# A change to a kernel

A Trainium2 kernel in raw Bass. Each change is traced through the code before it is run; then its result is given, and at the end why.

## The inputs

From the reference program:

~~~python
kernel_name = 'mk_decoder_preln_d4_seqx_r8_79ee2e'
~~~

The reference program's inputs, by name, type and shape:

~~~text
x: float32 [16, 128, 256]
ctx_1024: float32 [16, 128, 128]
fside_BxSx2_0: float32 [16, 128, 2]
mask_BxS2_bf1: bool [16, 128]
L0_attn_q_w: float32 [256, 256]
L0_attn_q_b: float32 [256]
L0_attn_k_w: float32 [256, 256]
L0_attn_k_b: float32 [256]
L0_attn_v_w: float32 [256, 256]
L0_attn_v_b: float32 [256]
L0_attn_o_w: float32 [256, 256]
L0_attn_o_b: float32 [256]
L0_xattn_Wq: float32 [256, 256]
L0_xattn_Wkv: float32 [128, 512]
L0_xattn_Wout: float32 [256, 256]
L0_xattn_bout: float32 [256]
L0_ffn_lut: float32 [16]
L0_ffn_gate_idx: int32 [688, 256]
L0_ffn_up_idx: int32 [688, 256]
L0_ffn_down_idx: int32 [256, 688]
L1_attn_Wq: float32 [256, 256]
L1_attn_bq: float32 [256]
L1_attn_Wk: float32 [256, 64]
L1_attn_bk: float32 [64]
L1_attn_Wv: float32 [256, 64]
L1_attn_bv: float32 [64]
L1_attn_Wo: float32 [64, 256]
L1_attn_bo: float32 [256]
L1_xattn_Wq: float32 [256, 2048]
L1_xattn_Wk: float32 [128, 1024]
L1_xattn_Wv: float32 [128, 1024]
L1_xattn_Wo: float32 [2048, 256]
L1_ffn_router_w: float32 [32, 256]
L1_ffn_e_bias: float32 [32]
L1_ffn_W_gate: float32 [32, 256, 128]
L1_ffn_W_up: float32 [32, 256, 128]
L1_ffn_W_down: float32 [32, 128, 256]
L1_ffn_shared_gate: float32 [256, 256]
L1_ffn_shared_up: float32 [256, 256]
L1_ffn_shared_down: float32 [256, 256]
L2_attn_Wq: float32 [256, 256]
L2_attn_bq: float32 [256]
L2_attn_Wk: float32 [64, 256]
L2_attn_bk: float32 [64]
L2_attn_Wv: float32 [64, 256]
L2_attn_bv: float32 [64]
L2_attn_Wo: float32 [256, 256]
L2_attn_bo: float32 [256]
L2_attn_q_gain: float32 [16]
L2_xattn_Wq: float32 [256, 256]
L2_xattn_bq: float32 [256]
L2_xattn_Wk: float32 [128, 256]
L2_xattn_bk: float32 [256]
L2_xattn_Wv: float32 [128, 256]
L2_xattn_bv: float32 [256]
L2_xattn_Wkv_dca: float32 [128, 512]
L2_xattn_bkv_dca: float32 [512]
L2_xattn_qn_w: float32 [16]
L2_xattn_qn_b: float32 [16]
L2_xattn_kn_w: float32 [16]
L2_xattn_kn_b: float32 [16]
L2_xattn_kn_dca_w: float32 [16]
L2_xattn_kn_dca_b: float32 [16]
L2_xattn_Wo: float32 [256, 256]
L2_xattn_bo: float32 [256]
L2_ffn_w_router: float32 [256, 8]
L2_ffn_w1: float32 [8, 256, 176]
L2_ffn_w2: float32 [8, 176, 256]
L2_ffn_w3: float32 [8, 256, 176]
L2_ffn_ws1: float32 [256, 352]
L2_ffn_ws2: float32 [352, 256]
L2_ffn_ws3: float32 [256, 352]
L3_attn_w_qkv: float32 [6144, 256]
L3_attn_w_out: float32 [256, 2048]
L3_xattn_Wq: float32 [256, 2048]
L3_xattn_Wk: float32 [128, 2048]
L3_xattn_Wv: float32 [128, 2048]
L3_xattn_Wo: float32 [2048, 256]
L3_xattn_gq: float32 [128]
L3_xattn_gk: float32 [128]
L3_ffn_router_weight: float32 [16, 256]
L3_ffn_e_bias: float32 [16]
L3_ffn_w_up: float32 [16, 256, 128]
L3_ffn_w_down: float32 [16, 128, 256]
L3_ffn_shared_up: float32 [256, 512]
L3_ffn_shared_down: float32 [512, 256]
~~~

## The kernel

This version passes the check below. Parts that the changes do not touch are left out, as marked.

~~~python
from contextlib import ExitStack
import numpy as np
import concourse.bass as bass
from concourse import mybir
ALU = mybir.AluOpType
ACT = mybir.ActivationFunctionType
AX = mybir.AxisListType
F32 = mybir.dt.float32
BF16 = mybir.dt.bfloat16
F16 = mybir.dt.float16
I32 = mybir.dt.int32
P = 128
NB = 16
D = 256
# ... lines 15 to 22 left out
W_SCALE = 256.0
# ... lines 24 to 38 left out
    def sb(self, name, shape, dtype=F32):
        return self.stack.enter_context(self.nc.sbuf_tensor(f"{self.name}_{name}", shape, dtype))
# ... lines 41 to 50 left out
class Core:
    def __init__(self, nc, ctx, consts):
        self.nc = nc
        sb = lambda n, s, d=F32: ctx.enter_context(nc.sbuf_tensor(n, s, d))
# ... lines 55 to 63 left out
        self.bank = [ctx.enter_context(nc.psum_tensor(f"bank{i}", [P, 512], F32)) for i in range(8)]
# ... lines 65 to 79 left out
class SplitWeights:
# ... lines 81 to 97 left out
    def split(self, pool, k):
# ... lines 99 to 161 left out
def ffn_layer(nc, core, name, w_in, w_down, width, act, router=None, per=1, split_ahead=()):
# ... lines 163 to 167 left out
    with Layer(nc, name) as L:
        sb, sem = L.sb, L.sem
# ... lines 170 to 209 left out
        with nc.Block() as block:
# ... lines 211 to 309 left out
            def _(pool):
# ... lines 311 to 315 left out
                def split(n, i, u):
# ... lines 317 to 454 left out
            r["bias"] = L.sb("bias", [P, experts])
# ... lines 456 to 556 left out
def placed_experts_layer(nc, core, name, w_in, w_down, placed, experts, capacity, tables):
    G = 4
    K_UP, K_DOWN = 1, 2
    with Layer(nc, name) as L:
        sb, sem = L.sb, L.sem
# ... lines 562 to 576 left out
        back = sb("back", [capacity, G, NB * P], F16)
# ... lines 578 to 600 left out
        with nc.Block() as block:
# ... lines 602 to 620 left out
            def _(pe):
# ... lines 622 to 669 left out
                def slot(e, j, i):
                    if returns(e, j):
                        give_back(e)
                    new, mid, end = (item(e, k) for k in (0, K_UP, K_DOWN))
# ... lines 674 to 683 left out
            def _(dve):
# ... lines 685 to 721 left out
                def slot(e, j, i):
                    new, mid, end = (item(e, k) for k in (-1, K_UP, K_DOWN))
# ... lines 724 to 733 left out
            def _(act):
# ... lines 735 to 753 left out
                def slot(e, j, i):
# ... lines 755 to 759 left out
                    new, mid, end = (item(e, k) for k in (0, K_UP, K_DOWN))
# ... lines 761 to 782 left out
class Norm:
# ... lines 784 to 815 left out
    def normalise(self, dve, b):
        dve.wait_ge(self.rstd_ready, b + 1)
        dve.wait_ge(self.turned, nth(b - 1))
        self.nc.vector.tensor_scalar(self.xn[:, :], pick(self.core.x[:, :, :], b), self.mv[0][:, 0:1],
                                     self.rstd[:, 0:1], ALU.subtract, ALU.mult).then_inc(self.xn_ready, 1)
# ... lines 821 to 827 left out
    def keep(self, act, b, u, users):
# ... lines 829 to 831 left out
        if self.halves:
# ... lines 833 to 837 left out
            self.nc.scalar.copy(self.xnT[u][0][:, :, :], self.whole[:, :, :]).then_inc(self.hi_kept, 1)
# ... lines 839 to 841 left out
    def second_half(self, pool, b, u):
        pool.wait_ge(self.hi_kept, b + 1)
        self.nc.gpsimd.tensor_tensor(self.xnT[u][1][:, :, :], self.whole[:, :, :], self.xnT[u][0][:, :, :],
                                     ALU.subtract).then_inc(self.split, 1)
def wide_attention_layer(nc, core, name, weights, kv_heads, prep, scale, ctxT=None,
                         tables=None, mask=None):
    HC = 4
    NC = 4
    KC = kv_heads // NC
    K_PROJ, K_S, K_E, K_P, K_O = NC, NC + 1, NC + 2, NC + 3, NC + 4
    wq, wk, wv, wo = weights
    with Layer(nc, name) as L:
        sb, sem = L.sb, L.sem
        b_q, b_k, b_v, b_s, b_p, b_o, b_y, b_t = core.bank
# ... lines 856 to 887 left out
        (q_made, k_made, v_made, q_parts, k_parts, sq_ready, ss_ready, rr_ready, q_ready, k_ready, q_turned, turned,
         qT_kept, kT_kept, v_kept, s_made, d_ready, e_ready, sum_ready, p_ready, p_turned, pT_kept,
         o_made, oT_kept, y_made, y_added) = (sem(n) for n in (
# ... lines 891 to 895 left out
        with nc.Block() as block:
# ... lines 897 to 919 left out
            def _(pe):
# ... lines 921 to 932 left out
                def project_out(it):
                    b, u, c, f = it
                    pe.wait_ge(oT_kept, nth(f))
# ... lines 936 to 944 left out
                def turn_q(it, after_norm):
                    b, u, c, f = it
                    pe.wait_ge(q_ready, f + 1)
                    pe.wait_ge(kT_kept, nth(f - 1))
                    if after_norm is not None:
                        pe.wait_ge(norm.kept, nth(after_norm))
                    for j in range(HC):
                        last = nc.tensor.transpose(b_t[:, P * j:P * j + P], q_tok[:, P * j:P * j + P],
                                                   core.ident[:, :])
                    last.then_inc(q_turned, 1)
                def turn_k(it):
                    b, u, c, f = it
                    pe.wait_ge(k_ready, f + 1)
                    pe.wait_ge(qT_kept, nth(f))
                    for j in range(HC):
                        last = nc.tensor.transpose(b_t[:, P * j:P * j + P], k_tok[:, P * j:P * j + P],
                                                   core.ident[:, :])
                    last.then_inc(turned, 1)
                def heads_out(it):
                    b, u, c, f = it
                    pe.wait_ge(pT_kept, nth(f))
                    pe.wait_ge(v_kept, nth(f))
                    pe.wait_ge(oT_kept, nth(f - 1))
                    for j in range(HC):
                        at = P * (j * KC // HC)
                        last = nc.tensor.matmul(b_o[:, P * j:P * j + P], v[c][:, at:at + P],
                                                pT[:, P * j:P * j + P], start=True, stop=True)
                    last.then_inc(o_made, 1)
# ... lines 973 to 988 left out
                def project_q(it):
                    b, u, c, f = it
                    if c == 0:
                        pe.wait_ge(norm.split, b + 1)
# ... lines 993 to 1036 left out
                def project_v(it):
                    b, u, c, f = it
                    w = KC * P
                    pe.wait_ge(v_kept, nth(f - 1))
# ... lines 1041 to 1070 left out
            def _(dve):
# ... lines 1072 to 1085 left out
                def residual(it):
                    b, u, c, f = it
                    dve.wait_ge(y_made, b + 1)
                    xb = pick(core.x[:, :, :], b).rearrange("p a d -> p (a d)")
                    nc.vector.scalar_tensor_tensor(xb, b_y[:, 0:D], 1.0 / W_SCALE, xb, ALU.mult, ALU.add
                                                   ).then_inc(y_added, 1)
                def keep_o(it):
                    b, u, c, f = it
                    dve.wait_ge(o_hi, f + 1)
                    nc.vector.tensor_tensor(oT[c % 2][1][:, :], b_o[:, :], oT[c % 2][0][:, :], ALU.subtract
                                            ).then_inc(oT_kept, 1)
# ... lines 1097 to 1139 left out
                def slot(b, u, c):
                    proj, sc, ex, pr, ou = (behind(b, u, c, k, NC) for k in (K_PROJ, K_S, K_E, K_P, K_O))
                    ln = behind(b, u, c, 0, NC)
# ... lines 1143 to 1170 left out
            def _(act):
# ... lines 1172 to 1175 left out
                def keep_probs(it):
# ... lines 1177 to 1179 left out
                    nc.scalar.copy(pT[:, :], b_p[:, :]).then_inc(pT_kept, 1)
                def keep_o(it):
                    b, u, c, f = it
                    act.wait_ge(o_made, nth(f))
                    nc.scalar.copy(oT[c % 2][0][:, :], b_o[:, :]).then_inc(o_hi, 1)
                def keep_q(it, made, value):
# ... lines 1186 to 1192 left out
                    else:
                        nc.scalar.copy(qT[c % 2][:, :], bank[:, :]).then_inc(qT_kept, 1)
                def keep_k(it, made):
# ... lines 1196 to 1199 left out
                    nc.scalar.copy(kT[c % 2][:, :], bank[:, 0:KC * P]).then_inc(kT_kept, 1)
                def keep_v(it):
# ... lines 1202 to 1204 left out
                    if mask is not None:
                        if c == 0:
                            act.wait_ge(mask_set, b + 1)
                        nc.scalar.activation(v[c][:, :], b_v[:, 0:KC * P], ACT.Copy,
                                             scale=mcol_b[u][:, 0:1]).then_inc(v_kept, 1)
                    else:
                        nc.scalar.activation(v[c][:, :], b_v[:, 0:KC * P], ACT.Copy, scale=1.0 / W_SCALE
                                             ).then_inc(v_kept, 1)
                def exponentials(it):
                    b, u, c, f = it
                    act.wait_ge(d_ready, nth(f))
                    act.wait_ge(p_turned, nth(f - 2))
                    nc.scalar.activation(prob[c % 2][:, :], dif[c % 2][:, :], ACT.Exp, scale=scale
                                         ).then_inc(e_ready, 1)
# ... lines 1219 to 1226 left out
                def slot(b, u, c):
# ... lines 1228 to 1243 left out
                    if c == 2 and behind(b, u, c, 0, NC):
                        norm.keep(act, b, u, ((v_made, nth(NC * (b - 2) + NC - 1)),)
                                  if not (isinstance(b, int) and b < 2) else ())
                        if ctxT is not None:
                            act.wait_ge(ctx_in[u], 16 * (b // 2 + 1))
                            nc.scalar.copy(cT16[u][0][:, :], cT[u][:, :]).then_inc(ctx_hi, 1)
# ... lines 1250 to 1292 left out
def after(eng, sem, n):
    if n > 0:
        eng.wait_ge(sem, n)
SHIFT = 64.0
def small_attention_layer(nc, core, name, weights, loaded, kind, scale, tables, ctxT=None):
    HD = {"axial": 8}.get(kind, 16)
    H = {"axial": 32, "summed": 4}.get(kind, 16)
    SLOT = 4 * HD if kind == "axial" else 64
    R = 1 if kind == "summed" else 2
    NT = 4 * R
    UB = H // NT
# ... lines 1304 to 1306 left out
    split = kind == "split"
# ... lines 1308 to 1314 left out
    F = H * HD
# ... lines 1316 to 1318 left out
    rounds = R if split else 1
    GB = R * NB
    head = lambda g, u, j: 4 * (UB * (g % R) + u) + j
# ... lines 1322 to 1329 stand in the diff
    value_of = lambda s: batch_at(s + LEAD - 1)
    rotate_of = lambda s: batch_at(s + 4)
    key_of = lambda s: batch_at(s + 3)
# ... lines 1333 to 1341 stand in the diff
        taken = []
# ... lines 1343 to 1351 left out
        b_q = b_a if ctxT is not None else b_kv
# ... lines 1353 to 1379 left out
        consts = {n: sb(f"t_{n}", shape, dt) for n, (shape, dt, _) in tables.items()}
# ... lines 1381 to 1386 left out
        if kind == "axial":
            rots = [sb(f"rot{i}", [P, D]) for i in range(2)]
            sin_t, cos_t, turns = (sb(n, [P, NB, HD]) for n in ("sin_t", "cos_t", "turns"))
            whole, angles_ready = sb("whole", [P, NB, HD], I32), sem("angles_ready")
# ... lines 1391 to 1402 stand in the diff
        if split:
# ... lines 1404 to 1406 left out
        (var_ready, rstd_ready, xn_ready, xn16_ready, xn_turned, xnT_kept, biased) = (sem(n) for n in (
            "var_ready", "rstd_ready", "xn_ready", "xn16_ready", "xn_turned", "xnT_kept", "biased"))
        (q_made, kv_made, q_read, k_read, v_kept, ss_ready, rr_ready, q_ready, k_ready, zq_ready, zk_ready) = (
            sem(n) for n in ("q_made", "kv_made", "q_read", "k_read", "v_kept", "ss_ready", "rr_ready",
# ... lines 1411 to 1414 left out
        (o_made, o_read, o_ready, o16_ready, o_turned, oT_kept, y_made, y_added) = (sem(n) for n in (
# ... lines 1416 to 1419 left out
        with nc.Block() as block:
            @block.sync
            def _(sp):
# ... lines 1423 to 1428 left out
                if ctxT is not None:
                    sp.dma_start(cT[:, :, :], ctxT.rearrange("b p t -> p b t")).then_inc(c_in, 16)
# ... lines 1431 to 1440 left out
            def _(pe):
                def turn_norm(b):
# ... lines 1443 to 1454 left out
                def project(b):
                    if b == 0:
                        pe.wait_ge(w_ready, 1)
# ... lines 1458 to 1465 stand in the diff
                                                    start=(n + k == 0), stop=(n == 2 and k == KD - 1))
                    last.then_inc(q_made, 1)
# ... lines 1468 to 1474 stand in the diff
                                                    start=(n + k == 0), stop=(n == 2 and k == parts - 1))
                    last.then_inc(kv_made, 1)
                def turn_k(b):
                    pe.wait_ge(zk_ready, b + 1)
                    after(pe, qT_kept, b if R == 2 else b - 1)
                    after(pe, q2_kept, min(R * b - 2, GB))
                    if kind == "axial":
                        after(pe, q2_also, min(R * b - 2, GB))
                    z = zk[b % NZ][:, :, :].rearrange("p (t a) w -> p t (a w)", t=NTK)
                    for t in range(NTK):
                        last = nc.tensor.transpose(turned16[0:TW, P * t:P * t + P], z[:, t, :], core.ident16[:, :])
                    last.then_inc(k_turned, 1)
                def turn_q(b):
                    pe.wait_ge(zq_ready, b + 1)
                    pe.wait_ge(kT_kept, min(b + (1 if R == 2 else 2), NB))
                    after(pe, q2_kept, min(R * b - 1, GB))
                    if kind == "axial":
                        after(pe, q2_also, min(R * b - 1, GB))
                    z = zq[b % NZ][:, :, :].rearrange("p (t a) w -> p t (a w)", t=NT)
                    for t in range(NT):
                        last = nc.tensor.transpose(turned16[0:TW, P * t:P * t + P], z[:, t, :], core.ident16[:, :])
                    last.then_inc(q_turned, 1)
# ... lines 1497 to 1520 left out
                def turn_again(g):
# ... lines 1522 to 1532 left out
                def scores_by_key(g, u):
# ... lines 1534 to 1559 left out
                def heads_out(g, u):
                    f, b = UB * g + u, g // R
                    if u == 0:
                        if g % R == 0:
                            pe.wait_ge(v_kept, b + 1)
# ... lines 1565 to 1569 left out
                    for j in range(4):
                        h = head(g, u, j)
                        at = W * (h % (H // rounds))
                        hv = W * (h // 4 if kind == "grouped" else h)
                        last = nc.tensor.matmul(b_o[:, at:at + P], pT[f % 3][:, j, :], v_all[b % NV][:, hv:hv + P],
                                                start=True, stop=True)
                    last.then_inc(o_made, 1)
# ... lines 1577 to 1585 stand in the diff
                            last = nc.tensor.transpose(a16[0:FW, at:at + P], o16[:, i, FW * k:FW * k + FW],
                                                       core.ident16[:, :])
# ... lines 1588 to 1595 stand in the diff
                                                    start=(n + k == 0), stop=(n == 2 and k == NF - 1))
                    last.then_inc(y_made, 1)
                pe.wait_ge(tables_ready, 1)
# ... lines 1599 to 1632 stand in the diff
                    nc.vector.memset(t, 0.0)
                dve.drain().then_inc(cleared, 1)
                dve.wait_ge(tables_in, 16 * sum(len(t[2]) for t in tables.values()))
                if causal:
                    nc.vector.tensor_copy(ident_b[:, :], core.ident[:, :])
                    for to, n in ((mask_b, "causal"), (maskT_b, "causalT")):
                        nc.vector.tensor_copy(to[:, :, :], consts[n][:, :].unsqueeze(1).to_broadcast([P, 4, P]))
# ... lines 1640 to 1697 left out
                def normalise(b):
                    dve.wait_ge(rstd_ready, b + 1)
                    after(dve, xn16_ready, b)
                    nc.vector.tensor_scalar(xn[:, :], core.x[:, b, :], mv[:, 0:1], rstd[:, 0:1],
                                            ALU.subtract, ALU.mult).then_inc(xn_ready, 1)
                def lower_norm(b):
                    dve.wait_ge(xn_hi, b + 1)
                    nc.vector.tensor_tensor(xn16[b % 2][:, 1, :], xn[:, :], xn16[b % 2][:, 0, :], ALU.subtract
                                            ).then_inc(xn16_ready, 1)
                def axial(b, second):
# ... lines 1708 to 1713 left out
                    x = src.rearrange("p (h d) -> p h d", h=H)
                    r = rots[second][:, :].rearrange("p (h d) -> p h d", h=H)
                    nc.vector.tensor_tensor(tok[:, :, :], x, cs, ALU.mult)
                    for i in range(2):
                        sn = sin_t[:, b:b + 1, i::2].to_broadcast([P, H, HD // 2])
                        last = nc.vector.tensor_tensor(r[:, :, i::2], x[:, :, 1 - i::2], sn, ALU.mult)
# ... lines 1720 to 1736 stand in the diff
                    sn = consts["sin"][:, :].unsqueeze(1).to_broadcast([P, 8, 8])
                    turns_ = [rot[:, 64 * i:64 * i + 64].rearrange("p (h d) -> p h d", h=8) for i in range(4)]
# ... lines 1739 to 1745 left out
                    for i, (tok, ready) in enumerate(((q_tok[b % 2], q_ready), (k_tok[b % 2], k_ready))):
                        s = slice(4 * i, 4 * i + 4)
# ... lines 1748 to 1763 stand in the diff
                    nc.vector.tensor_reduce(ss[:, :], r, AX.X, ALU.add)
# ... lines 1765 to 1767 left out
                    nc.vector.tensor_tensor(a, x, consts["cos"][:, :].unsqueeze(1).to_broadcast([P, 20, HD]), ALU.mult)
# ... lines 1769 to 1775 left out
                def grouped_norm(b, a):
# ... lines 1777 to 1783 left out
                                            ).then_inc(q_ready, 1)
# ... lines 1785 to 1795 stand in the diff
                                                   ALU.mult, ALU.add).then_inc(q_read, 1)
                    dve.wait_ge(kv_made, b + 1)
                    kv = b_kv[:, :].rearrange("p (h a d) -> p h a d", h=H, a=2)
                    bias = consts["bias"][:, D:].rearrange("p (h a d) -> p h a d", h=H, a=2)
                    nc.vector.scalar_tensor_tensor(x[:, H:, :], kv[:, :, 0, :], 1.0 / W_SCALE, bias[:, :, 0, :],
                                                   ALU.mult, ALU.add)
                    after(dve, v_kept, b)
# ... lines 1803 to 1808 stand in the diff
                    dve.drain()
# ... lines 1810 to 1813 left out
                    wb = consts["affine_w"][:, :].rearrange("p (a d) -> p a d", a=2).unsqueeze(2).to_broadcast(
# ... lines 1815 to 1827 left out
                prepare = {"axial": axial, "summed": summed, "grouped": grouped, "split": layered}[kind]
# ... lines 1829 to 1863 left out
                def residual(b):
                    dve.wait_ge(y_made, b + 1)
                    dve.wait_ge(biased, b + 1)
                    nc.vector.scalar_tensor_tensor(core.x[:, b, :], b_a[:, 0:D], 1.0 / W_SCALE, core.x[:, b, :],
                                                   ALU.mult, ALU.add).then_inc(y_added, 1)
                def keep_also(g):
# ... lines 1870 to 1874 left out
                                                     turned16[rows, 0:4 * P].rearrange("p (j q) -> p j q", j=4))
# ... lines 1876 to 1909 stand in the diff
                    act.wait_ge(angles_ready, 2)
# ... lines 1911 to 1913 left out
                for key, w in wide_w.items():
                    nc.scalar.activation(w16[key][0][0:w.shape[0]], w, ACT.Copy, scale=W_SCALE).then_inc(w_hi, 1)
                def keep_norm(b):
                    act.wait_ge(xn_turned, b + 1)
                    after(act, q_made, b)
                    nc.scalar.copy(xnT16[:, :, :, :].rearrange("p i k t -> p (i k t)"), a16[:, 0:2 * D]
                                   ).then_inc(xnT_kept, 1)
                def keep_qT(b):
                    act.wait_ge(q_turned, b + 1)
                    after(act, s_made, UB * R * (b - 1))
                    nc.scalar.copy(qT[b % 2][0:TW, :, :].rearrange("p n t -> p (n t)"), turned16[0:TW, 0:P * NT]
                                   ).then_inc(qT_kept, 1)
                def keep_kT(b):
                    act.wait_ge(k_turned, b + 1)
                    after(act, st_made, UB * R * (b - NK + 1))
                    if kind != "summed" and b >= 2:
                        act.wait_ge(k_spread[b % 2], 16 * UB * (b // 2))
                    nc.scalar.copy(kT[b % NK][0:TW, :, :].rearrange("p n t -> p (n t)"), turned16[0:TW, 0:P * NTK]
                                   ).then_inc(kT_kept, 1)
# ... lines 1933 to 1944 left out
                def exponentials(g, u):
                    f = UB * g + u
                    act.wait_ge(st_made, f + 1)
                    after(act, o_made, f - 2)
                    nc.scalar.activation(pT[f % 3][:, :, :].rearrange("p h k -> p (h k)"), b_st[f % 2][:, :], ACT.Exp,
                                         scale=scale).then_inc(e_ready, 1)
                def keep_values(b):
                    after(act, o_made, UB * R * (b - NV + 1))
                    if kind == "axial":
                        act.wait_ge(k_read, b + 1)
                        nc.scalar.activation(v[b % NV][:, :, 0:HD], b_kv[:, D:2 * D].rearrange("p (h d) -> p h d", h=H),
# ... lines 1956 to 1962 stand in the diff
                        src = v_raw[:, :].rearrange("p (h d) -> p h d", h=H)
                        for a in range(parts):
                            at = (HD + 1) * a
                            last = nc.scalar.activation(v[b % NV][:, :, at:at + HD], src, ACT.Copy,
                                                        scale=consts["part"][:, a:a + 1])
                        last.then_inc(v_kept, 1)
                def keep_oT(b):
                    act.wait_ge(o_turned, b + 1)
                    after(act, y_made, b)
                    nc.scalar.copy(oT16[0:FW, :, :, :].rearrange("p i k t -> p (i k t)"), a16[0:FW, 0:2 * NF * P]
                                   ).then_inc(oT_kept, 1)
                def upper_norm(b):
                    act.wait_ge(xn_ready, b + 1)
                    after(act, xn_turned, b - 1)
                    nc.scalar.copy(xn16[b % 2][:, 0, :], xn[:, :]).then_inc(xn_hi, 1)
                def upper_q(b):
                    act.wait_ge(q_ready, b + 1)
                    after(act, q2_turned, R * (b - NZ + 1))
                    twice = zq[b % NZ][:, :, 0:4 * HD].rearrange("p h (a d) -> p h a d", d=HD)[:, :, 0:3:2, :]
                    nc.scalar.copy(twice, q_tok[b % 2][:, :, :].unsqueeze(2).to_broadcast([P, H, 2, HD])
                                   ).then_inc(q_hi, 1)
                def upper_k(b):
                    act.wait_ge(k_ready, b + 1)
                    after(act, k_turned, b - NZ + 1)
                    z, src = zk[b % NZ], k_tok[b % 2]
                    nc.scalar.copy(z[:, :, 0:2 * HD].rearrange("p h (a d) -> p h a d", d=HD),
                                   src[:, :, :].unsqueeze(2).to_broadcast([P, HK, 2, HD])).then_inc(k_hi, 1)
                def upper_out(b):
                    act.wait_ge(o_ready, b + 1)
                    after(act, o_turned, b)
                    nc.scalar.copy(o16[:, 0, :], o_tok[:, :, :].rearrange("p h d -> p (h d)")).then_inc(o_hi, 1)
# ... lines 1994 to 2024 stand in the diff
            def _(pool):
                for u in range(NZ):
                    nc.gpsimd.memset(zq[u][:, :, :], 0.0)
                    nc.gpsimd.memset(zk[u][:, :, :], 0.0)
                for u in range(NV):
# ... lines 2030 to 2056 left out
                def split_ctx(b):
# ... lines 2058 to 2068 left out
                def head_rsqrt(b):
                    pool.wait_ge(ss_ready, b + 1)
                    nc.gpsimd.tensor_tensor(rr[:, :], ss[:, :], core.minus_half[:, 0:n_rr], ALU.pow
                                            ).then_inc(rr_ready, 1)
# ... lines 2073 to 2084 left out
                    nc.gpsimd.tensor_tensor(o16[:, 1, :], o_tok[:, :, :].rearrange("p h d -> p (h d)"), o16[:, 0, :],
                                            ALU.subtract).then_inc(o16_ready, 1)
# ... lines 2087 to 2108 stand in the diff
        self.nc, self.cols = nc, indices.shape[1] // NB
# ... lines 2110 to 2144 left out
def linear_attention_layer(nc, core, name, weights, loaded, tables, look_up):
    H, HD, EPS = 16, 16, 1e-6
# ... lines 2147 to 2149 left out
    K_PROJ, K_KV, K_OUT, K_Y = 1, 2, 3, 4
    peeled = 3
    with Layer(nc, name) as L:
        sb, sem = L.sb, L.sem
# ... lines 2154 to 2156 left out
        raw, low, e = sb("raw", [P, 512]), sb("low", [P, 512]), sb("e", [P, 512])
# ... lines 2158 to 2162 left out
        consts = {n: sb(f"t_{n}", [P, w]) for n, (w, _) in tables.items()}
        tables_in, tables_done = sem("tables_in"), sem("tables_done")
        (qkv_made, low_ready, e_ready, feat_ready, turned, qT_kept, kv_made, kv_kept, o_made, o_kept,
         o_turned, oT_kept, y_made, y_kept) = (sem(n) for n in (
             "qkv_made", "low_ready", "e_ready", "feat_ready", "turned", "qT_kept", "kv_made", "kv_kept",
             "o_made", "o_kept", "o_turned", "oT_kept", "y_made", "y_kept"))
        with nc.Block() as block:
            @block.sync
            def _(sp):
                for n, (_, src) in tables.items():
                    sp.dma_start(consts[n][:, :], src).then_inc(tables_in, 16)
# ... lines 2174 to 2176 left out
            def _(pe):
# ... lines 2178 to 2181 left out
                def project(b, u):
                    pe.wait_ge(norm.kept, nth(b))
                    pe.wait_ge(feat_ready, nth(b - 1))
                    for bank, w, n in ((b_qk, wqk, 512), (b_v, wv, D)):
                        for k in range(KD):
                            last = nc.tensor.matmul(bank[:, 0:n], norm.xnT[u][:, k, :], w[:, k, :],
                                                    start=(k == 0), stop=(k == KD - 1))
                    last.then_inc(qkv_made, 1)
# ... lines 2190 to 2209 left out
                def turn_out(b, u):
                    pe.wait_ge(o_kept, nth(b))
                    pe.wait_ge(oT_kept, nth(b - 1))
                    for k in range(KD):
                        last = nc.tensor.transpose(b_ot[:, P * k:P * k + P], o_tok[:, P * k:P * k + P], core.ident[:, :])
                    last.then_inc(o_turned, 1)
                def project_out(b, u):
                    pe.wait_ge(oT_kept, nth(b))
                    pe.wait_ge(y_kept, nth(b - 1))
                    for k in range(KD):
                        last = nc.tensor.matmul(b_y[:, 0:D], oT[:, k, :], wo[:, k, :],
                                                start=(k == 0), stop=(k == KD - 1))
                    last.then_inc(y_made, 1)
                def slot(b, u, c):
                    pj, kvs, out, fin = (behind(b, u, c, k, 1) for k in (K_PROJ, K_KV, K_OUT, K_Y))
# ... lines 2225 to 2238 left out
            def _(dve):
# ... lines 2240 to 2244 left out
                def features(b, u, new):
# ... lines 2246 to 2248 left out
                    nc.vector.tensor_scalar(low[:, :], raw[:, :], 0.0, None, ALU.min).then_inc(low_ready, 1)
# ... lines 2250 to 2277 left out
                def residual(b, u):
                    dve.drain()
                    dve.wait_ge(y_made, nth(b))
                    xb = pick(core.x[:, :, :], b).rearrange("p a d -> p (a d)")
                    nc.vector.tensor_tensor(yb[:, :], b_y[:, 0:D], consts["out_bias"][:, :], ALU.add
                                            ).then_inc(y_kept, 1)
                    dve.drain()
                    nc.vector.tensor_tensor(xb, xb, yb[:, :], ALU.add)
                def slot(b, u, c):
                    pj, kvs, out, fin = (behind(b, u, c, k, 1) for k in (K_PROJ, K_KV, K_OUT, K_Y))
                    new = behind(b, u, c, 0, 1)
# ... lines 2289 to 2308 left out
            def _(act):
# ... lines 2310 to 2312 left out
                def slot(b, u, c):
                    pj, kvs, out, fin = (behind(b, u, c, k, 1) for k in (K_PROJ, K_KV, K_OUT, K_Y))
                    if fin:
                        act.wait_ge(o_turned, nth(fin[0]))
                        held(act, y_made, nth(fin[0] - 1))
                        nc.scalar.copy(oT[:, :, :].rearrange("p k t -> p (k t)"), b_ot[:, 0:D]).then_inc(oT_kept, 1)
# ... lines 2319 to 2325 left out
                    if pj:
                        act.wait_ge(low_ready, nth(pj[0]))
                        act.wait_ge(feat_ready, nth(pj[0] - 1))
# ... lines 2329 to 2431 left out
def program(nc, a, out, layers):
    with ExitStack() as ctx:
# ... lines 2434 to 2483 left out
        get = lambda n: ahead.get(n, ())
# ... lines 2485 to 2531 left out
~~~

## The check

Each version is built for the chip and then run in the instruction-level simulator with its race detector on. The run must end, and the outputs must be finite and agree with the reference within bounds. A version can fail by a data race, a semaphore race, a deadlock, NaN or inf, wrong values, a read of memory that it has not written, or a refusal by the build. The simulator fills memory that was never written with NaN and refuses most reads of bytes that still belong to an earlier tile.

## Change 1, to the kernel above

~~~diff
--- before.py
+++ after.py
@@ -1322,8 +1322,8 @@
     def batch_at(step):
         b, rest = divmod(step, R)
         return b if rest == 0 and 0 <= b < NB else None
-    LEAD = 6 if kind in ("grouped", "split") else 4
-    STEPS = range(-LEAD - 2, GB + 4)
+    LEAD = {"axial": 4, "summed": 5}.get(kind, 6)
+    STEPS = range(-LEAD - 2, GB + R + 3)
     weigh_of = lambda s: batch_at(s + LEAD + 2)
     norm_of = lambda s: batch_at(s + LEAD + 1)
     project_of = lambda s: batch_at(s + LEAD)
@@ -1333,9 +1333,11 @@
     split_of = lambda s: batch_at(s + 2)
     turn_of = lambda s: batch_at(s + 1)
     close_of = lambda s: batch_at(s - R - 1)
-    finish_of = lambda s: batch_at(s - R - 2)
-    NZ, NK, NV = (2, 2, LEAD // 2 + 1) if R == 2 else (3, 3, 5)
-    AHEAD = (LEAD + R + 2) // R
+    finish_of = lambda s: batch_at(s - 2 * R - 1)
+    add_of = lambda s: batch_at(s - 2 * R - 2)
+    NZ, NK, NV = (2, 3, LEAD // 2 + 1) if R == 2 else (3, 3, 5)
+    AHEAD = (LEAD + 2 * R + 1) // R
+    LATE = 0 if kind == "axial" else 1
     block_of = lambda s: s if 0 <= s < GB else None
     with Layer(nc, name) as L:
         sb, sem = L.sb, L.sem
@@ -1391,12 +1393,13 @@
         q_tok = [sb(f"q_tok{u}", [P, H, HD]) for u in range(2)]
         k_tok = [sb(f"k_tok{u}", [P, HK, HD]) for u in range(2)]
         if kind == "summed":
-            rot, raw, pair = sb("rot", [P, D]), sb("raw", [P, 384]), sb("pair", [P, 2, 4, 16])
+            rot, pair = sb("rot", [P, D]), sb("pair", [P, 2, 4, 16])
         if kind == "grouped":
-            rot, raw, turnd = sb("rot", [P, 320]), sb("raw", [P, 384]), sb("turnd", [P, 320])
+            rot, turnd = sb("rot", [P, 320]), sb("turnd", [P, 320])
         if split:
             rot, v_raw = sb("rot", [P, 512]), sb("v_raw", [P, D])
-            raws = [sb(f"raw{u}", [P, 512]) for u in range(2)]
+        if kind != "axial":
+            raws = [sb(f"raw{u}", [P, 512 if split else 384]) for u in range(2)]
         if kind in ("grouped", "split"):
             n_rr = 20 if kind == "grouped" else 32
             ss, rr = sb("ss", [P, n_rr]), sb("rr", [P, n_rr])
@@ -1458,8 +1461,6 @@
                     pe.wait_ge(xnT_kept, b + 1)
                     if ctxT is None:
                         after(pe, q_read, b)
-                    else:
-                        after(pe, oT_kept, b - AHEAD + 1)
                     for n, (i, j) in enumerate(HALVES):
                         for k in range(KD):
                             last = nc.tensor.matmul(b_q[:, 0:QW], xnT16[:, i, k, :], w16["q"][j][:, k, :],
@@ -1468,7 +1469,8 @@
                 def project_ctx(b):
                     pe.wait_ge(c_split, b + 1)
                     after(pe, k_read, b)
-                    after(pe, v_kept, b)
+                    if kind == "axial":
+                        after(pe, v_kept, b)
                     for n, (i, j) in enumerate(HALVES):
                         for k in range(parts):
                             last = nc.tensor.matmul(b_kv[:, :], c16[b % 2][:, k, i, :], w16["kv"][j][:, k, :],
@@ -1577,9 +1579,7 @@
                 def turn_out(b):
                     pe.wait_ge(o16_ready, b + 1)
                     after(pe, y_added, b)
-                    pe.wait_ge(xnT_kept, min(b + AHEAD + 1, NB))
-                    if ctxT is not None and b + AHEAD >= NB:
-                        pe.wait_ge(q_read, NB)
+                    pe.wait_ge(q_read if ctxT is not None else xnT_kept, min(b + AHEAD + 1, NB))
                     for i in range(2):
                         for k in range(NF):
                             at = P * (NF * i + k)
@@ -1588,8 +1588,6 @@
                     last.then_inc(o_turned, 1)
                 def project_out(b):
                     pe.wait_ge(oT_kept, b + 1)
-                    if ctxT is not None:
-                        pe.wait_ge(q_read, min(b + AHEAD + 1, NB))
                     for n, (i, j) in enumerate(HALVES):
                         for k in range(NF):
                             last = nc.tensor.matmul(b_a[:, 0:D], oT16[0:FW, i, k, :], w16["o"][j][0:FW, k, :],
@@ -1599,34 +1597,35 @@
                 for s in STEPS:
                     new, back = block_of(s), block_of(s - 1)
                     pj, kt, tn, fin = project_of(s), split_of(s), turn_of(s), finish_of(s)
-                    if new is not None:
-                        for u in range(min(2, UB)):
+                    for u in range(min(2, UB)):
+                        if new is not None:
                             scores(new, u)
+                    for u in range(min(2, UB)):
+                        if back is not None:
+                            scores_by_key(back, u)
+                    if kt is not None:
+                        turn_k(kt)
+                    if tn is not None:
+                        turn_q(tn)
                     if pj is not None:
-                        turn_norm(pj)
                         if ctxT is not None:
                             project_ctx(pj)
-                    if back is not None:
-                        scores_by_key(back, 0)
-                    if fin is not None:
-                        turn_out(fin)
+                        turn_norm(pj)
                     for u in range(UB):
-                        if back is not None and u + 1 < UB:
-                            scores_by_key(back, u + 1)
-                        if pj is not None and u == 0:
-                            project(pj)
-                        if kt is not None and u == UB // 4:
-                            turn_k(kt)
-                        if tn is not None and u == UB // 4:
-                            turn_q(tn)
+                        if fin is not None and u == UB // 2:
+                            turn_out(fin)
+                        if back is not None:
+                            heads_out(back, u)
                         if new is not None and u + 2 < UB:
                             scores(new, u + 2)
-                        if fin is not None and u == UB - 1:
-                            project_out(fin)
-                        if new is not None and u == UB - 1:
-                            turn_again(new)
-                        if back is not None:
-                            heads_out(back, u)
+                        if back is not None and u + 2 < UB:
+                            scores_by_key(back, u + 2)
+                    if new is not None:
+                        turn_again(new)
+                    if pj is not None:
+                        project(pj)
+                    if fin is not None:
+                        project_out(fin)
             @block.vector
             def _(dve):
                 for t in diagonal + (q2X if spread else []):
@@ -1720,17 +1719,18 @@
                     last.then_inc(read, 1)
                     dve.drain()
                     nc.vector.tensor_tensor(tok[:, :, :], tok[:, :, :], r, ALU.add).then_inc(ready, 1)
-                def summed(b, second):
-                    if second:
-                        return
+                def summed(b, stage):
+                    if stage == 1:
+                        return summed_turned(b)
                     dve.wait_ge(q_made, b + 1)
-                    after(dve, v_kept, b)
-                    nc.vector.scalar_tensor_tensor(raw[:, :], b_q[:, 0:384], 1.0 / W_SCALE, consts["bias"][:, :],
+                    after(dve, v_kept, b - 1)
+                    nc.vector.scalar_tensor_tensor(raws[b % 2][:, :], b_q[:, 0:384], 1.0 / W_SCALE, consts["bias"][:, :],
                                                    ALU.mult, ALU.add).then_inc(q_read, 1)
-                    dve.drain()
-                    nc.vector.tensor_reduce(pair[:, 0, :, :], raw[:, 0:D].rearrange("p (h g d) -> p h d g", h=4, g=4),
+                def summed_turned(b):
+                    dve.drain()
+                    nc.vector.tensor_reduce(pair[:, 0, :, :], raws[b % 2][:, 0:D].rearrange("p (h g d) -> p h d g", h=4, g=4),
                                             AX.X, ALU.add)
-                    nc.vector.tensor_copy(pair[:, 1, :, :], raw[:, D:D + 64].rearrange("p (h d) -> p h d", h=4))
+                    nc.vector.tensor_copy(pair[:, 1, :, :], raws[b % 2][:, D:D + 64].rearrange("p (h d) -> p h d", h=4))
                     dve.drain()
                     x = pair[:, :, :, :].rearrange("p a h d -> p (a h) d")
                     cs = consts["cos"][:, :].unsqueeze(1).to_broadcast([P, 8, 8])
@@ -1748,16 +1748,19 @@
                         nc.vector.tensor_tensor(tok[:, :, 0:8], turns_[0][:, s, :], turns_[1][:, s, :], ALU.subtract)
                         nc.vector.tensor_tensor(tok[:, :, 8:16], turns_[2][:, s, :], turns_[3][:, s, :], ALU.add)
                         dve.drain().then_inc(ready, 1)
-                def grouped(b, second):
+                def grouped(b, stage):
                     a = turnd[:, :].rearrange("p (h d) -> p h d", h=20)
-                    if second:
+                    if stage == 1:
+                        return grouped_squares(b, a)
+                    if stage == 2:
                         return grouped_norm(b, a)
                     dve.wait_ge(q_made, b + 1)
-                    after(dve, v_kept, b)
-                    nc.vector.scalar_tensor_tensor(raw[:, :], b_q[:, 0:384], 1.0 / W_SCALE, consts["bias"][:, :],
+                    after(dve, v_kept, b - 1)
+                    nc.vector.scalar_tensor_tensor(raws[b % 2][:, :], b_q[:, 0:384], 1.0 / W_SCALE, consts["bias"][:, :],
                                                    ALU.mult, ALU.add).then_inc(q_read, 1)
-                    dve.drain()
-                    x = raw[:, 0:320].rearrange("p (h d) -> p h d", h=20)
+                def grouped_squares(b, a):
+                    dve.drain()
+                    x = raws[b % 2][:, 0:320].rearrange("p (h d) -> p h d", h=20)
                     r = rot[:, :].rearrange("p (h d) -> p h d", h=20)
                     nc.vector.tensor_tensor(r, x, x, ALU.mult)
                     dve.drain()
@@ -1785,11 +1788,13 @@
                     nc.vector.tensor_tensor(k_tok[b % 2][:, :, :], a[:, 16:20, :],
                                             ss[:, 16:20].unsqueeze(2).to_broadcast([P, 4, HD]), ALU.mult
                                             ).then_inc(k_ready, 1)
-                def layered(b, second):
+                def layered(b, stage):
                     n = 2 * H
                     x = raws[b % 2][:, :].rearrange("p (h d) -> p h d", h=n)
                     four = lambda t: t.rearrange("p (a h d) -> p a h d", a=2, h=H)
-                    if second:
+                    if stage == 1:
+                        return layered_squares(b, x, four)
+                    if stage == 2:
                         return layered_norm(b, x, four)
                     dve.wait_ge(q_made, b + 1)
                     nc.vector.scalar_tensor_tensor(raws[b % 2][:, 0:D], b_q[:, 0:D], 1.0 / W_SCALE, consts["bias"][:, 0:D],
@@ -1803,6 +1808,8 @@
                     nc.vector.scalar_tensor_tensor(v_raw[:, :].rearrange("p (h d) -> p h d", h=H), kv[:, :, 1, :],
                                                    1.0 / W_SCALE, bias[:, :, 1, :], ALU.mult, ALU.add
                                                    ).then_inc(k_read, 1)
+                def layered_squares(b, x, four):
+                    n = 2 * H
                     dve.drain()
                     r = rot[:, :].rearrange("p (h d) -> p h d", h=n)
                     nc.vector.tensor_tensor(r, x, x, ALU.mult)
@@ -1876,34 +1883,38 @@
                     last.then_inc(q2_also, 1)
                 for s in STEPS:
                     new, done = block_of(s), block_of(s - 2)
-                    wg, ln, pj, rt, fin = weigh_of(s), norm_of(s), project_of(s), rotate_of(s), finish_of(s - 1)
+                    wg, ln, pj, vl, rt, ad = (weigh_of(s), norm_of(s), project_of(s), value_of(s), rotate_of(s),
+                                              add_of(s))
+                    if ad is not None:
+                        residual(ad)
                     if done is not None and (rounds > 1 or done % R == R - 1):
                         keep_out(done)
-                    if fin is not None:
-                        residual(fin)
-                    if ln is not None and R == 1:
-                        normalise(ln)
+                    if R == 1:
+                        if pj is not None:
+                            lower_norm(pj)
+                        if ln is not None:
+                            normalise(ln)
                     for u in range(UB):
                         if new is not None:
                             find_max(new, u)
-                        if ln is not None and R == 2 and u == 0:
+                        if pj is not None and R == 2 and u == 0:
+                            lower_norm(pj)
+                        if vl is not None and u == 0:
+                            prepare(vl, 0)
+                        if ln is not None and R == 2 and u == UB - 1:
                             normalise(ln)
                         if wg is not None and u == 0:
                             moments(wg)
-                        if pj is not None and kind == "axial" and u == 2:
-                            prepare(pj, False)
+                        if vl is not None and kind == "axial" and u == 2:
+                            prepare(vl, 1)
                     if new is not None:
                         keep_max(new)
-                    if ln is not None:
-                        lower_norm(ln)
-                    if pj is not None and kind == "axial":
-                        prepare(pj, True)
                     if new is not None and kind == "axial":
                         keep_also(new)
+                    if vl is not None and kind != "axial":
+                        prepare(vl, 1)
                     if rt is not None and kind in ("grouped", "split"):
-                        prepare(rt, True)
-                    if pj is not None and kind != "axial":
-                        prepare(pj, False)
+                        prepare(rt, 2)
             @block.scalar
             def _(act):
                 if kind == "axial":
@@ -1956,7 +1967,7 @@
                                              ACT.Copy, scale=1.0 / W_SCALE).then_inc(v_kept, 1)
                     elif causal:
                         act.wait_ge(q_read, b + 1)
-                        nc.scalar.copy(v[b % NV][:, :, 0:HD], raw[:, D + 64:D + 128].rearrange("p (h d) -> p h d", h=4)
+                        nc.scalar.copy(v[b % NV][:, :, 0:HD], raws[b % 2][:, D + 64:D + 128].rearrange("p (h d) -> p h d", h=4)
                                        ).then_inc(v_kept, 1)
                     else:
                         act.wait_ge(k_read, b + 1)
@@ -1994,31 +2005,33 @@
                 act.wait_ge(zeroed, 1)
                 for s in STEPS:
                     new, back = block_of(s), block_of(s - 1)
-                    ln, pj, vl, ky, sp_, tn, cl, fin = (norm_of(s), project_of(s), value_of(s), key_of(s), split_of(s),
+                    ln, pj, vl, ky, sp_, tn, cl, fin = (norm_of(s), project_of(s), value_of(s - LATE), key_of(s), split_of(s),
                                                         turn_of(s), close_of(s), finish_of(s))
+                    if back is not None:
+                        exponentials(back, 0)
+                    if back is not None and UB > 1:
+                        exponentials(back, 1)
+                    if sp_ is not None:
+                        keep_kT(sp_)
+                    if tn is not None:
+                        keep_qT(tn)
                     if pj is not None:
                         keep_norm(pj)
-                    if back is not None:
-                        exponentials(back, 0)
+                    for u in range(2, UB):
+                        if back is not None:
+                            exponentials(back, u)
+                    if sp_ is not None:
+                        upper_q(sp_)
+                    if cl is not None:
+                        upper_out(cl)
+                    if fin is not None:
+                        keep_oT(fin)
+                    if ln is not None:
+                        upper_norm(ln)
                     if vl is not None:
                         keep_values(vl)
-                    if fin is not None:
-                        keep_oT(fin)
-                    if cl is not None:
-                        upper_out(cl)
-                    for u in range(UB):
-                        if back is not None and u + 1 < UB:
-                            exponentials(back, u + 1)
-                        if sp_ is not None and u == UB // 4:
-                            keep_kT(sp_)
-                        if tn is not None and u == UB // 4:
-                            keep_qT(tn)
-                        if sp_ is not None and u == 0:
-                            upper_q(sp_)
-                        if ln is not None and u == UB // 2:
-                            upper_norm(ln)
-                        if ky is not None and u == UB - 1:
-                            upper_k(ky)
+                    if ky is not None:
+                        upper_k(ky)
                     if new is not None:
                         keep_q2T(new)
             @block.gpsimd
@@ -2087,22 +2100,22 @@
                 if not split:
                     pool.wait_ge(tables_in, 16 * sum(len(t[2]) for t in tables.values()))
                 for s in STEPS:
-                    wg, ln, pj, ky, sp_, cl = (weigh_of(s), norm_of(s), project_of(s), key_of(s), split_of(s),
+                    wg, ln, vl, ky, sp_, cl = (weigh_of(s), norm_of(s), value_of(s), key_of(s), split_of(s),
                                                close_of(s))
                     if wg is not None:
                         rsqrt(wg)
                     if cl is not None:
                         lower_out(cl)
                     if ln is not None:
-                        if ctxT is not None:
-                            split_ctx(ln)
                         add_bias(ln)
+                    if wg is not None and ctxT is not None:
+                        split_ctx(wg)
                     if sp_ is not None:
                         lower_q(sp_)
                     if ky is not None:
                         lower_k(ky)
-                    if pj is not None and kind in ("grouped", "split"):
-                        head_rsqrt(pj)
+                    if vl is not None and kind in ("grouped", "split"):
+                        head_rsqrt(vl)
 class LookUp:
     ENTRIES = 16
     def __init__(self, nc, core, L, indices, table, out):
~~~

### Trace

1. Hunks in order.
 - Schedule constants: LEAD (axial 4, summed 5, others 6), STEPS, `finish_of`, new `add_of`, NK 2→3 for R == 2, AHEAD, LATE.
 - `raw` becomes `raws[2]` for summed and grouped.
 - PE `project` loses its `oT_kept` wait; `project_ctx` keeps `v_kept` for axial only.
 - `turn_out` waits `q_read` or `xnT_kept`; `project_out` loses `q_read`.
 - PE step order is rewritten.
 - DVE `summed`, `grouped` and `layered` gain stages; the DVE loop is reordered.
 - `keep_values` reads `raws[b % 2]`; the ACT and Pool loops are reordered.

2. Range ends. R=2, GB=32: STEPS ends at 36. `finish_of` is batch_at(s-5), so b=15 falls at s=35; `add_of` is s-6, so 15 falls at 36. R=1, GB=16: the last step is 19, fin 15 is at 18 and add 15 at 19. The first step, -LEAD-2, gives weigh 0. Every batch is covered.

3. Bank `b_a`. It carries the norm transposes, q (with ctx), the output transposes and y. Is a removed wait needed? For R=2, `turn_norm` and `project` of p run at even s, p=(s+LEAD)/2; `turn_out` and `project_out` of f=(s-5)/2 run at odd s. At odd s the latest projection is p=(s-1+LEAD)/2, so p-f is 4 (axial) or 5 (LEAD 6). AHEAD = (LEAD+5)//2 gives 4 and 5. `min(b + AHEAD + 1, NB)` is therefore p+1, and `q_read` at that value means q(p) has been read, which follows its `xnT_kept`. `project_out` follows `oT_kept`, with no other `b_a` write between, so its old `q_read` wait is redundant. For R=1, pj=s+5 and fin=s-3: difference 8 = AHEAD, and q goes to `b_kv`.

4. The reverse direction: `turn_norm(p)` must follow the read of y. At even s the last finished f is (s-6)/2, that is p-AHEAD-1, so p-AHEAD additions are needed. The old schedule needed the same expression: old R=2 had p-f = AHEAD in one step with `turn_norm` first. The wait itself is among left-out lines 1443 to 1454; its form cannot be read, but the required count in terms of AHEAD has not moved. The `oT_kept` wait removed from `project` covered an output transpose between `turn_norm` and `project`; with ctx (R=2) none remains there.

5. `b_kv`. Does split lose protection without `v_kept`? Its k and v are both read by DVE, and `k_read` is attached to the later read into `v_raw`; `after(pe, k_read, b)` covers the bank. Axial's ACT reads `b_kv` directly and keeps `v_kept`. For no-ctx kinds, `after(pe, q_read, b)` stays in `project`.

6. `raws`. Summed batch 2 writes `raws[0]` after `v_kept` ≥ 1, so ACT's copy of batch 0 is done. Batch 3 needs 2. DVE's own stage-1 reads of b-2 precede, with the `dve.drain()` of b-1's stage 1 between. `summed_turned`, `grouped_squares` and `layered_squares` each open with `dve.drain()` after stage 0. No `raw` name remains in printed lines, and `n` is redefined in `layered_squares`. ACT waits `q_read` b+1 before reading.

7. Stage timing, grouped and split: stages 0 and 1 at s=2b-5, `head_rsqrt(vl)` there too, stage 2 at 2b-4 and `upper_k` at 2b-3. `ss`, `rr`, `rot` and `turnd` of b are consumed by 2b-4, before b+1's stage 1 at 2b-3. `v_raw` is rewritten at 2b-3 under `v_kept` b+1, and LATE puts `keep_values(b)` at 2b-4. Axial: both stages at 2b-3, with `keep_values` and `upper_k` later in that ACT step.

8. `v` depth. Axial NV=3: `keep_values(b)` at 2b-3 needs blocks up to 2b-5, whose `heads_out` is at 2b-4. Grouped NV=4: at 2b-4 it needs blocks up to 2b-7. Summed NV=5: at b-3 it needs blocks up to b-5, done at b-4.

9. `kT` with NK=3, R=2. `keep_kT(b)` waits `st_made` UB·2·(b-2), so batch b-3's reads of `kT[b % 3]` are over. Spread reads: `k_spread[b % 2]` at 16·UB·(b//2) proves batch b-2's copies finished; b-3's were proven by `keep_kT(b-1)` on the same ACT queue. Does the spread's destination rotate by NK as well, or only by two? With the looser `st_made` wait a two-deep destination could be overwritten early. The spread's allocation, DMA and own waits are left out, so this stays open, with no printed line against it.

10. Turn bank `turned16`. R=2: `turn_k(b)` at 2b-2 needs q2_kept 2b-2, from `turn_again` up to 2b-3; `turn_q(b)` at 2b-1 needs 2b-1 and kT_kept b+1. R=1: `turn_k(s+2)` precedes `turn_q(s+1)`, which needs kT_kept s+3; that is exactly the count. `turn_k(b)` asks qT_kept b-1, from `turn_q(b-2)` a step earlier.

11. Cycles inside a step. `scores_by_key(back, 0..1)` precede `heads_out`; their banks alternate by f % 2 and were emptied a step earlier. `exponentials(back, 0..1)` need o_made f-2, also earlier. With UB=4, `scores_by_key(back, 2)` follows `heads_out(back, 0)`, which needs the first exponential, early on ACT. `turn_out` needs `q_read(p)` from DVE's `prepare(vl, 0)` after `find_max(new, 0)`; its scores lead the PE step. ACT's `upper_out(cl)` needs o_turned cl, which is this step's `turn_out(cl-1)`; that waits nothing ACT does later. `residual(ad)` needs y_made from PE's previous step and stands first in the DVE step, and PE's `y_added` waits name no later addition.

12. Norm chain. R=1: `lower_norm(s+5)` runs before `normalise(s+6)`, which runs before `moments(s+7)`, so, with `normalise`'s wait on `xn16_ready` and the drain in `moments`, `xn` and `mv` are consumed before rewriting, and `xn_hi` comes from ACT one step earlier. R=2: `normalise` at odd s, `moments` and `lower_norm` at the next even s. Pool's `add_bias(ln)` may wait for the now later `normalise`, but PE and ACT need no Pool result made after it to reach that DVE point: `turn_q` uses `lower_q` from the previous step. `split_ctx(wg)` runs two steps before `project_ctx`; c16[b % 2] was used by b-2 two steps before that.

13. First trip of `project_ctx(0)`, now before `turn_norm(0)`: `c_split` comes from Pool, whose program also feeds the norm chain that `turn_norm` waits on. Left-out setup lines hide the weight wait, yet `project_ctx` already stood ahead of `project`'s `w_ready`.

14. Weighing: every printed count matches the new distances. The riskiest access is `turn_out` writing `b_a` with ctx, closed by `pe.wait_ge(q_read if ctxT is not None else xnT_kept, min(b + AHEAD + 1, NB))`. The residual doubt is the hidden spread destination under NK=3, which would be a race. The forecast is a pass.

Verdict before the run: it passes the check (chance of passing: 75 in 100).

### Result

The version passed the check. It also gave the right result on a Trainium2 chip.

## Why change 1 passed

A near version deadlocked:

~~~text
DeadlockException: Deadlock detected!
simulate(): machine quiescent with 30 timeline(s) still parked — deadlock:
  core 0 I-7513: parked on SemWait { wait: SyncWait { sync_type: semaphore, id: 117, ant_name: Some("l1a_xn16_ready"), wait_mode: sem_ge_imm, wait_value: Some(1), wait_reg: None }, receive_overhead_ns: 29 }
  core 0 I-8620: parked on SemWait { wait: SyncWait { sync_type: semaphore, id: 117, ant_name: Some("l1a_xn16_ready"), wait_mode: sem_ge_imm, wait_value: Some(1), wait_reg: None }, receive_overhead_ns: 7 }
[cut]
~~~

From that version to this one:

~~~diff
--- before.py
+++ after.py
@@ -1890,10 +1890,13 @@
                     if done is not None and (rounds > 1 or done % R == R - 1):
                         keep_out(done)
-                    if ln is not None and R == 1:
-                        normalise(ln)
+                    if R == 1:
+                        if pj is not None:
+                            lower_norm(pj)
+                        if ln is not None:
+                            normalise(ln)
                     for u in range(UB):
                         if new is not None:
                             find_max(new, u)
-                        if pj is not None and u == 0:
+                        if pj is not None and R == 2 and u == 0:
                             lower_norm(pj)
                         if vl is not None and u == 0:
~~~

The riskiest place is the DVE order for `R == 1`, the summed kind. `normalise(b)` has `after(dve, xn16_ready, b)`, and the DVE itself raises `xn16_ready` in `lower_norm`. With LEAD 5, ln is s+6 and pj is s+5, so one step holds `normalise(1)` and `lower_norm(0)`. At s = -6 `normalise(0)` has no wait on `xn16_ready`, since `after` skips a count of 0. At s = -5 `normalise(1)` waits for 1, which only `lower_norm(0)` gives. The code's own queue order decides it: the increment has to stand in front of the wait on the same engine.

In this version the `if R == 1:` block calls `lower_norm(pj)` first. It needs `xn_hi` 1, which ACT's `upper_norm(0)` gives in the step before.

The near version called `normalise(ln)` in front of the loop and `lower_norm(pj)` at `u == 0`, so the DVE waited for its own later instruction. The message fits: two instructions, I-7513 and I-8620, are parked on `l1a_xn16_ready` at 1. One is likely `normalise(1)`; the other is likely PE's `turn_norm(0)`, whose lines are left out.

For `R == 2`, `lower_norm` runs at even s and the next `normalise` at odd s, so `u == 0` is early enough there.

The trace in hindsight. Step 6's "No `raw` name remains in printed lines" is too wide: `linear_attention_layer` prints a `raw` of its own, which the change does not touch.

Step 12 decided it: "`lower_norm(s+5)` runs before `normalise(s+6)`". It used that order to protect `xn` and `mv`, and did not add that the reverse order would make the DVE wait on itself; step 11, on cycles, left that pair out.

Step 9's doubt about the spread's destination under NK=3 showed no fault in this run; its lines are left out. Steps 4 and 13 also rested on left-out waits, of `turn_norm` and of the weights, and step 12's remark on `add_bias` on unseen Pool lines. The chip run gave the right result as well.

To carry over. When a schedule change moves calls on one engine, check for each wait whether that same engine makes the increment, and place the incrementing call in front of the first wait above zero, in the same step or an earlier one, separately for each value of a parameter such as R.
